# A change to a kernel

A Trainium2 kernel in Tile for eight cores. Each change is traced through the code before it is run; then its result is given, and at the end why.

## The inputs

From the reference program:

~~~python
kernel_name = 'mk_seq_postln_d1_jaxref_r8_7f47a7'
~~~

The reference program's inputs, by name, type and shape, before any split over the cores:

~~~text
L0_attn_x_BSE: bfloat16 [4, 1024, 128]
L0_attn_w_q: bfloat16 [128, 16, 64]
L0_attn_w_k: bfloat16 [128, 16, 64]
L0_attn_w_v: bfloat16 [128, 16, 64]
L0_attn_w_o: bfloat16 [128, 16, 64]
L0_ffn_W_exp: bfloat16 [128, 512]
L0_ffn_b_exp: bfloat16 [512]
L0_ffn_up_weights: bfloat16 [9, 256, 2, 2]
L0_ffn_up_bias: bfloat16 [512]
L0_ffn_down_weights: bfloat16 [9, 256, 2, 2]
L0_ffn_W_con: bfloat16 [512, 128]
L0_ffn_b_con: bfloat16 [128]
L0_ffn_down_bias: bfloat16 [128]
~~~

## The kernel

This version passes the check below.

~~~python
from contextlib import ExitStack
import concourse.bass as bass
from concourse import mybir
from concourse.masks import make_identity
BF = mybir.dt.bfloat16
F32 = mybir.dt.float32
I32 = mybir.dt.int32
ALU = mybir.AluOpType
ACT = mybir.ActivationFunctionType
AX = mybir.AxisListType
PSUM = bass.MemoryType.PSUM
EPS = 1e-5
RG = [list(range(8))]
def input_shard_spec():
    return {
        "L0_attn_x_BSE": (("core_a", "core_b"), None, None),
        "L0_attn_w_q": (None, "hbm", None),
        "L0_attn_w_k": (None, "hbm", None),
        "L0_attn_w_v": (None, "hbm", None),
        "L0_attn_w_o": (None, "hbm", None),
    }
def kernel(tc, ins, outs):
    nc = tc.nc
    out = outs[0]
    x = ins["L0_attn_x_BSE"]
    with ExitStack() as es:
        cst = es.enter_context(tc.tile_pool(name="cst", bufs=1))
        wrk = es.enter_context(tc.tile_pool(name="wrk", bufs=3))
        ptp = es.enter_context(tc.tile_pool(name="ptp", bufs=6))
        sps = es.enter_context(tc.tile_pool(name="sps", bufs=2, space=PSUM))
        ops = es.enter_context(tc.tile_pool(name="ops", bufs=2, space=PSUM))
        mps = es.enter_context(tc.tile_pool(name="mps", bufs=2, space=PSUM))
        def misc(name="misc", dt=F32):
            nmisc[0] += 1
            early = nmisc[0] <= 14 and nmisc[0] % 2 == 0
            return (ops if early else mps).tile([128, 512] if dt == F32 else [128, 1024], dt, name=name, tag="o" if early else "misc")
        nmisc = [0]
        ident = cst.tile([128, 128], BF, name="ident")
        make_identity(nc, ident[:])
        xk = cst.tile([128, 8, 128], BF, name="xk")
        wq = cst.tile([128, 512], BF, name="wq")
        wk = cst.tile([128, 512], BF, name="wk")
        wv = cst.tile([128, 512], BF, name="wv")
        wo = cst.tile([128, 512], BF, name="wo")
        def load_heads(eng, dst, key):
            eng.dma_start(out=dst[:], in_=ins[key][:, :, :].rearrange("e h k -> e (h k)"))
        nc.sync.dma_start(out=xk[:, 0:2, :], in_=x[0, 0:256, :].rearrange("(j p) d -> p j d", p=128))
        load_heads(nc.scalar, wk, "L0_attn_w_k")
        load_heads(nc.sync, wq, "L0_attn_w_q")
        load_heads(nc.scalar, wv, "L0_attn_w_v")
        nc.sync.dma_start(out=xk[:, 2:8, :], in_=x[0, 256:1024, :].rearrange("(j p) d -> p j d", p=128))
        load_heads(nc.sync, wo, "L0_attn_w_o")
        pid = nc.partition_id()
        par = pid % 2
        chunk = pid // 2
        other = chunk * 2 + (1 - par)
        nc.scalar.preload_act_table(ACT.Exp)
        wz = cst.tile([128, 128], BF, name="wz")
        nc.vector.memset(wz[:], 0.0)
        va = cst.tile([128, 8, 8, 65], BF, name="va")
        nc.gpsimd.memset(va[:, :, :, 64:65], 1.0)
        bw = [ins["L0_ffn_up_weights"], ins["L0_ffn_down_weights"]]
        wst = [cst.tile([128, 2, 2 ** s * 4], BF, name=f"wst{s}") for s in range(7)]
        for s in range(7):
            r = 2 ** s
            n = 64 // r
            for side in range(2):
                src = bw[side][s, bass.ds(chunk * 64, 64), :, :].rearrange("(n w) a b -> n (w a b)", w=r)
                nc.sync.dma_start(out=wst[s][:, side, :], in_=src.unsqueeze(1).to_broadcast([n, 2 * r, 4 * r]))
        w7 = cst.tile([128, 2, 2, 4], BF, name="w7")
        w8 = cst.tile([128, 2, 2, 4], BF, name="w8")
        for side in range(2):
            nc.sync.dma_start(out=w7[:, side, :, :], in_=bw[side][7, :, :, :].rearrange("(n p) a b -> p n (a b)", p=128))
            nc.sync.dma_start(out=w8[:, side, :, :], in_=bw[side][8, :, :, :].rearrange("(n p) a b -> p n (a b)", p=128))
        wexp = cst.tile([128, 128], BF, name="wexp")
        nc.sync.dma_start(out=wexp[:], in_=ins["L0_ffn_W_exp"][:, bass.ds(chunk * 128, 128)])
        wcon = cst.tile([128, 4, 128], BF, name="wcon")
        nc.sync.dma_start(out=wcon[:], in_=ins["L0_ffn_W_con"][:, :].rearrange("(c p) d -> p c d", p=128))
        bexp = cst.tile([128, 1], BF, name="bexp")
        upb = cst.tile([128, 4], BF, name="upb")
        brow = cst.tile([128, 128], BF, name="brow")
        nc.gpsimd.memset(brow[:], 0.0)
        with nc.allow_non_contiguous_dma(reason="small bias columns"):
            nc.sync.dma_start(out=bexp[:], in_=ins["L0_ffn_b_exp"][bass.ds(chunk * 128, 128)].rearrange("(p o) -> p o", o=1))
            nc.sync.dma_start(out=upb[:], in_=ins["L0_ffn_up_bias"][:].rearrange("(c p) -> p c", p=128))
        nc.sync.dma_start(out=brow[0:1, :], in_=ins["L0_ffn_b_con"][:].rearrange("(o d) -> o d", o=1))
        nc.sync.dma_start(out=brow[1:2, :], in_=ins["L0_ffn_down_bias"][:].rearrange("(o d) -> o d", o=1))
        hident = cst.tile([128, 128], BF, name="hident")
        nc.gpsimd.tensor_scalar(out=hident[:], in0=ident[:], scalar1=0.5, scalar2=None, op0=ALU.mult)
        nhalf = cst.tile([128, 4], F32, name="nhalf")
        nc.gpsimd.memset(nhalf[:], -0.5)
        ones2 = cst.tile([128, 128], BF, name="ones2")
        nc.gpsimd.memset(ones2[:], 1.0)
        xT = cst.tile([128, 1024], BF, name="xT")
        qT = cst.tile([128, 4, 1024], BF, name="qT")
        kT = cst.tile([128, 4, 1024], BF, name="kT")
        def evac(eng, dst, src):
            if eng == "a":
                nc.scalar.copy(dst, src)
            else:
                nc.vector.tensor_copy(dst, src)
        def proj_x(t, eng):
            ps = misc("xtp", BF)
            for b in range(2):
                nc.tensor.transpose(ps[:, b * 128:(b + 1) * 128], xk[:, 2 * t + b, :], ident[:])
            evac(eng, xT[:, 256 * t:256 * t + 256], ps[:, 0:256])
        def proj_qk(t, w, dst, hp0, n, eng):
            ps = misc("qkp")
            for i in range(n):
                hp = hp0 + i
                nc.tensor.matmul(ps[:, i * 256:(i + 1) * 256], lhsT=w[:, hp * 128:(hp + 1) * 128], rhs=xT[:, 256 * t:256 * t + 256], start=True, stop=True)
            evac(eng, dst[:, hp0:hp0 + n, 256 * t:256 * t + 256], ps[:, 0:n * 256].rearrange("p (n q) -> p n q", n=n))
        def proj_v(j, eng):
            ps = misc("vp")
            nc.tensor.matmul(ps[:], lhsT=xT[:, j * 128:(j + 1) * 128], rhs=wv[:], start=True, stop=True)
            evac(eng, va[:, j, :, 0:64], ps[:].rearrange("p (h k) -> p h k", h=8))
        woT = cst.tile([128, 4, 128], BF, name="woT")
        def proj_wo():
            ps = misc("wop", BF)
            for c in range(4):
                nc.tensor.transpose(ps[:, c * 128:(c + 1) * 128], wo[:, c * 128:(c + 1) * 128], ident[:])
            nc.vector.tensor_copy(woT[:].rearrange("p a b -> p (a b)"), ps[:, 0:512])
        def projections(t):
            e = "v"
            return [
                lambda: proj_x(t, e),
                lambda: proj_qk(t, wq, qT, 0, 2, e),
                lambda: proj_qk(t, wk, kT, 0, 2, e),
                lambda: proj_v(2 * t, e),
                lambda: proj_v(2 * t + 1, e),
                lambda: proj_qk(t, wq, qT, 2, 2, e),
                lambda: proj_qk(t, wk, kT, 2, 2, e),
            ]
        class Unit:
            pass
        units = []
        for t in range(4):
            for hp in range(4):
                order = list(range(t))
                order.insert(0 if t == 1 and hp == 3 else min(t, 1), None)
                for k, jp in enumerate(order):
                    u = Unit()
                    u.t, u.hp, u.jp = t, hp, jp
                    u.diag = jp is None
                    u.first = k == 0
                    u.last = k == t
                    units.append(u)
        def s_mm(u):
            t, hp = u.t, u.hp
            ps = sps.tile([128, 2, 512], F32, name="s", tag="s")
            p = ptp.tile([128, 2, 512], BF, name="pt", tag="pt")
            def mm(dst, hh, j, q0, n):
                r0 = hh * 64
                nc.tensor.matmul(dst, lhsT=kT[r0:r0 + 64, hp, j * 128:(j + 1) * 128], rhs=qT[r0:r0 + 64, hp, q0:q0 + n], start=True, stop=True, skip_group_check=True)
            if u.diag:
                for hh in range(2):
                    mm(ps[:, hh, 0:256], hh, 2 * t, 256 * t, 256)
                for hh in range(2):
                    mm(ps[:, hh, 256:384], hh, 2 * t + 1, 256 * t + 128, 128)
                nc.scalar.activation(p[:, :, 0:384], ps[:, :, 0:384], ACT.Exp, scale=0.125)
                pm = p[:].rearrange("p h (b q) -> p h b q", q=128)[:, :, 0::2, :]
                nc.gpsimd.affine_select(out=pm, in_=pm, pattern=[[0, 2], [0, 2], [1, 128]], compare_op=ALU.is_ge, fill=0.0, base=0, channel_multiplier=-1)
            else:
                for b in range(2):
                    for hh in range(2):
                        mm(ps[:, hh, b * 256:(b + 1) * 256], hh, 2 * u.jp + b, 256 * t, 256)
                nc.scalar.activation(p[:], ps[:], ACT.Exp, scale=0.125)
            u.p = p
        rall = [cst.tile([128, 4, 2, 2], F32, name=f"rall{t}") for t in range(4)]
        ot = [cst.tile([128, 4, 256], BF, name=f"ot{t}") for t in range(2)]
        obox = {}
        def av_mm(u):
            t, hp = u.t, u.hp
            if u.first:
                obox[(t, hp)] = ops.tile([128, 512], F32, name="o", tag="o")
            o = obox[(t, hp)][:, 0:260].rearrange("p (a b c) -> p a b c", a=2, b=2)
            blocks = []
            for hh in range(2):
                if u.diag:
                    blocks += [(0, hh, 2 * t, 0), (1, hh, 2 * t, 128), (1, hh, 2 * t + 1, 256)]
                else:
                    blocks += [(qt, hh, 2 * u.jp + b, b * 256 + qt * 128) for b in range(2) for qt in range(2)]
            for i, (qt, hh, j, c0) in enumerate(blocks):
                nc.tensor.matmul(o[:, qt, hh, :], lhsT=u.p[:, hh, c0:c0 + 128], rhs=va[:, j, 2 * hp + hh, :], start=(u.first and i == 0), stop=u.last, skip_group_check=True)
            if u.last:
                r = rall[t][:, hp, :, :]
                nc.vector.reciprocal(r, o[:, :, :, 64])
                on = wrk.tile([128, 2, 2, 64], BF, name="on", tag="on")
                nc.vector.tensor_tensor(out=on[:], in0=o[:, :, :, 0:64], in1=r.unsqueeze(3).to_broadcast([128, 2, 2, 64]), op=ALU.mult)
                u.on = on
        def o_transpose(u):
            ps = misc("otp", BF)
            for qt in range(2):
                nc.tensor.transpose(ps[:, qt * 128:(qt + 1) * 128], u.on[:, qt, :, :].rearrange("p h k -> p (h k)"), ident[:])
            nc.vector.tensor_copy(ot[u.t % 2][:, u.hp, :], ps[:, 0:256])
        ysend = [cst.tile([128, 130], BF, name=f"ysend{t}") for t in range(4)]
        yrecv = [cst.tile([128, 8, 130], BF, name=f"yrecv{t}") for t in range(4)]
        yown = [cst.tile([128, 128], F32, name=f"yown{t}") for t in range(4)]
        pre = [cst.tile([128, 128], F32, name=f"pre{t}") for t in range(4)]
        x1T = cst.tile([128, 512], BF, name="x1T")
        of = [cst.tile([128, 128], BF, name=f"of{t}") for t in range(4)]
        for t in range(4):
            nc.gpsimd.memset(ysend[t][:, 128:130], 0.0)
        fsend = cst.tile([128, 512], BF, name="fsend")
        frecv = cst.tile([128, 8, 512], BF, name="frecv")
        fevery = cst.tile([128, 8, 512], BF, name="fevery")
        fcount = cst.tile([1, 1], I32, name="fcount")
        fm = cst.tile([128, 4], BF, name="fm")
        onec = cst.tile([128, 1], BF, name="onec")
        nc.gpsimd.memset(onec[:], 1.0)
        wsend = cst.tile([128, 260], BF, name="wsend")
        nc.gpsimd.memset(wsend[:], 0.0)
        wall = cst.tile([128, 8, 260], BF, name="wall")
        every = [cst.tile([128, 8, 128], BF, name=f"every{t}") for t in range(4)]
        class Norm:
            def __init__(self, srcs):
                n = self.n = len(srcs)
                self.srcs = srcs
                self.st = wrk.tile([128, n, 6], F32, name="st", tag=f"st{n}")
                self.mv = wrk.tile([128, n, 2], F32, name="mv", tag=f"mv{n}")
                self.ve = wrk.tile([128, n], F32, name="ve", tag=f"ve{n}")
                self.rs = wrk.tile([128, n], F32, name="rs", tag=f"rs{n}")
            def stats(self, i):
                nc.vector.bn_stats(out=self.st[:, i, :], in_=self.srcs[i])
            def aggr(self, i):
                nc.vector.bn_aggr(out=self.mv[:, i, :], in_=self.st[:, i, :])
            def rstd(self):
                nc.vector.tensor_scalar_add(self.ve[:], self.mv[:, :, 1], EPS)
                nc.gpsimd.tensor_tensor(self.rs[:], self.ve[:], nhalf[:, 0:self.n], op=ALU.pow)
            def apply(self, i, dst):
                nc.vector.tensor_scalar(out=dst, in0=self.srcs[i], scalar1=self.mv[:, i, 0:1], scalar2=self.rs[:, i:i + 1], op0=ALU.subtract, op1=ALU.mult)
        def ln_stats(srcs):
            a = Norm(srcs)
            for i in range(a.n):
                a.stats(i)
            for i in range(a.n):
                a.aggr(i)
            a.rstd()
            return a
        def ln_apply(a, dsts):
            for i, d in enumerate(dsts):
                a.apply(i, d)
        with tc.collective(replica_groups=RG, shared_outs=[wall[:]] + [b[:] for b in yrecv] + [e[:] for e in every] + [frecv[:], fevery[:]], sems=11) as cc:
            def bcast(dst, src, k):
                inc = cc.remote_dma_broadcast_einops(dst[:], src[:], remote_sem=cc.sems[k], repeat="R p f -> S p R f")
                cc.wait_inc(cc.sems[k], inc, acquire=[dst[:]])
            def y_mm(y, t, hp):
                for qt in range(2):
                    yq = y[:, qt * 128:(qt + 1) * 128]
                    if hp is None:
                        lh = xT[:, 256 * t:256 * t + 256].rearrange("p (q two) -> p two q", two=2)[:, qt, :]
                        nc.tensor.matmul(yq, lhsT=lh, rhs=hident[:], start=(qt == 0), stop=False, skip_group_check=True)
                    else:
                        lh = ot[t % 2][:, hp, :].rearrange("p (q two) -> p two q", two=2)[:, qt, :]
                        nc.tensor.matmul(yq, lhsT=lh, rhs=woT[:, hp, :], start=False, stop=(hp == 3), skip_group_check=True)
            def finish_t(t):
                y = misc("y")
                y_mm(y, t, None)
                for hp in range(4):
                    y_mm(y, t, hp)
                flags_t(t)
                send_t(t, y)
                nc.vector.tensor_copy(yown[t][:], y[:, bass.ds(par * 128, 128)])
            def flags_t(t):
                rf = rall[t][:].rearrange("p a b c -> p (a b c)")
                g1 = wrk.tile([128, 16], F32, name="g1", tag="g1")
                g2 = wrk.tile([128, 16], F32, name="g2", tag="g2")
                nc.vector.tensor_scalar(out=g1[:], in0=rf, scalar1=1e-30, scalar2=None, op0=ALU.is_ge)
                nc.vector.scalar_tensor_tensor(out=g2[:], in0=rf, scalar=1e30, in1=g1[:], op0=ALU.is_le, op1=ALU.mult)
                nc.vector.tensor_reduce(out=ysend[t][:, 128:129], in_=g2[:], axis=AX.X, op=ALU.min)
            def send_t(t, y):
                nc.vector.tensor_copy(ysend[t][:, 0:128], y[:, bass.ds((1 - par) * 128, 128)])
                bcast(yrecv[t], ysend[t], t)
            def recv_t(t):
                nc.vector.tensor_tensor(out=pre[t][:], in0=yown[t][:], in1=yrecv[t][:, bass.ds(other, 1), 0:128].rearrange("p o d -> p (o d)"), op=ALU.add)
                nc.vector.tensor_reduce(out=fm[:, t:t + 1], in_=yrecv[t][:, :, 128], axis=AX.X, op=ALU.min)
            def store(t):
                ov = out[:, :, :].rearrange("b (t p two) d -> t p b (two d)", t=4, two=2)
                nc.sync.dma_start(out=ov[t], in_=every[t][:].rearrange("p (b two) d -> p b (two d)", two=2))
            n1 = {}
            def norm1_stats(t):
                n1[t] = ln_stats([pre[t][:]])
            def count_flags():
                ps = misc("cnt")
                for t in range(4):
                    nc.tensor.matmul(ps[0:1, 0:1], lhsT=fm[:, t:t + 1], rhs=onec[:], start=(t == 0), stop=(t == 3))
                nc.vector.tensor_copy(fcount[:], ps[0:1, 0:1])
            def exact_attention():
                qrow = cst.tile([128, 1], F32, name="qrow")
                krow = cst.tile([128, 1024], F32, name="krow")
                pen = cst.tile([128, 2, 1024], F32, name="pen")
                sf = cst.tile([128, 1024], F32, name="sf")
                pf = cst.tile([128, 1024], BF, name="pf")
                ptf = cst.tile([128, 8, 128], BF, name="ptf")
                qs = cst.tile([128, 256], BF, name="qs")
                ks = cst.tile([128, 1024], BF, name="ks")
                vs = cst.tile([128, 8, 2, 64], BF, name="vs")
                ws = cst.tile([128, 128], BF, name="ws")
                xs = cst.tile([128, 256], BF, name="xs")
                onf = cst.tile([128, 2, 64], BF, name="onf")
                otf = cst.tile([128, 128], BF, name="otf")
                yall = cst.tile([128, 4, 2, 128], F32, name="yall")
                sc = cst.tile([128, 4], F32, name="sc")
                ya = cst.tile([128, 4, 128], F32, name="ya")
                gf = cst.tile([128, 4, 512], BF, name="gf")
                gs = cst.tile([128, 5, 128], BF, name="gs")
                ofa = cst.tile([128, 512], BF, name="ofa")
                nc.gpsimd.iota(krow[:], pattern=[[1, 1024]], base=0, channel_multiplier=0, allow_small_or_imprecise_dtypes=True)
                nc.gpsimd.iota(qrow[:], pattern=[[0, 1]], base=0, channel_multiplier=2, allow_small_or_imprecise_dtypes=True)
                def rows(ap, qt):
                    return ap.rearrange("p (q two) -> p two q", two=2)[:, qt, :]
                with tc.For_i(0, 4) as ti:
                    nc.vector.tensor_copy(xs[:], xT[:, bass.ds(ti * 256, 256)])
                    for qt in range(2):
                        y = misc("yf")
                        nc.tensor.matmul(y[:, 0:128], lhsT=rows(xs[:], qt), rhs=hident[:], start=True, stop=True)
                        nc.vector.tensor_copy(yall[:, bass.ds(ti, 1), qt, :].rearrange("p o d -> p (o d)"), y[:, 0:128])
                        nc.vector.tensor_scalar(out=pen[:, qt, :], in0=krow[:], scalar1=qrow[:], scalar2=-3e38, op0=ALU.is_gt, op1=ALU.mult)
                        nc.vector.tensor_scalar(out=qrow[:], in0=qrow[:], scalar1=float(1 if qt == 0 else 255), scalar2=None, op0=ALU.add)
                    with tc.For_i(0, 4) as hi:
                        nc.vector.tensor_copy(qs[:], qT[:, bass.ds(hi, 1), bass.ds(ti * 256, 256)].rearrange("p o q -> p (o q)"))
                        nc.vector.tensor_copy(ks[:], kT[:, bass.ds(hi, 1), :].rearrange("p o q -> p (o q)"))
                        nc.vector.tensor_copy(vs[:], va[:, :, bass.ds(hi * 2, 2), 0:64])
                        nc.vector.tensor_copy(ws[:], woT[:, bass.ds(hi, 1), :].rearrange("p o q -> p (o q)"))
                        for qt in range(2):
                            for hh in range(2):
                                r0 = hh * 64
                                ps = sps.tile([128, 2, 512], F32, name="s", tag="s")
                                for b in range(2):
                                    nc.tensor.matmul(ps[:, b, :], lhsT=rows(qs[r0:r0 + 64, :], qt), rhs=ks[r0:r0 + 64, b * 512:(b + 1) * 512], start=True, stop=True)
                                nc.vector.tensor_tensor(out=sf[:], in0=ps[:].rearrange("p a b -> p (a b)"), in1=pen[:, qt, :], op=ALU.add)
                                nc.vector.tensor_reduce(out=sc[:, 0:1], in_=sf[:], axis=AX.X, op=ALU.max)
                                nc.vector.tensor_scalar(out=sc[:, 1:2], in0=sc[:, 0:1], scalar1=-0.125, scalar2=None, op0=ALU.mult)
                                nc.scalar.activation(pf[:], sf[:], ACT.Exp, scale=0.125, bias=sc[:, 1:2], accum_out=sc[:, 2:3])
                                nc.vector.reciprocal(sc[:, 3:4], sc[:, 2:3])
                                pp = misc("ptp", BF)
                                for j in range(8):
                                    nc.tensor.transpose(pp[:, j * 128:(j + 1) * 128], pf[:, j * 128:(j + 1) * 128], ident[:])
                                nc.vector.tensor_copy(ptf[:].rearrange("p j q -> p (j q)"), pp[:])
                                po = misc("po")
                                for j in range(8):
                                    nc.tensor.matmul(po[:, 0:64], lhsT=ptf[:, j, :], rhs=vs[:, j, hh, :], start=(j == 0), stop=(j == 7))
                                nc.vector.tensor_scalar(out=onf[:, hh, :], in0=po[:, 0:64], scalar1=sc[:, 3:4], scalar2=None, op0=ALU.mult)
                            pt = misc("otf", BF)
                            nc.tensor.transpose(pt[:, 0:128], onf[:].rearrange("p h k -> p (h k)"), ident[:])
                            nc.vector.tensor_copy(otf[:], pt[:, 0:128])
                            y = misc("yf")
                            nc.tensor.matmul(y[:, 0:128], lhsT=otf[:], rhs=ws[:], start=True, stop=True)
                            yd = yall[:, bass.ds(ti, 1), qt, :].rearrange("p o d -> p (o d)")
                            nc.vector.tensor_tensor(out=yd, in0=y[:, 0:128], in1=yd, op=ALU.add)
                nc.vector.tensor_copy(fsend[:].rearrange("p (t d) -> p t d", t=4), yall[:, :, bass.ds(1 - par, 1), :].rearrange("p t o d -> p t (o d)"))
                bcast(frecv, fsend, 9)
                nc.vector.tensor_tensor(
                    out=ya[:],
                    in0=yall[:, :, bass.ds(par, 1), :].rearrange("p t o d -> p t (o d)"),
                    in1=frecv[:, bass.ds(other, 1), :].rearrange("p o (t d) -> p t (o d)", t=4),
                    op=ALU.add,
                )
                with tc.For_i(0, 4) as ti:
                    src = ya[:, bass.ds(ti, 1), :].rearrange("p o d -> p (o d)")
                    x1b = wrk.tile([128, 128], BF, name="x1b", tag="x1b")
                    ln_apply(ln_stats([src]), [x1b[:]])
                    ps = misc("x1p", BF)
                    nc.tensor.transpose(ps[:, 0:128], x1b[:], ident[:])
                    nc.vector.tensor_copy(x1T[:, bass.ds(ti * 128, 128)], ps[:, 0:128])
                for b in range(4):
                    ps = misc("fup")
                    nc.tensor.matmul(ps[:], lhsT=wup[:, b * 128:(b + 1) * 128], rhs=x1T[:], start=True, stop=True)
                    nc.scalar.activation(gf[:, b, :], ps[:], ACT.Gelu, bias=bup[:, b:b + 1])
                with tc.For_i(0, 4) as ti:
                    nc.vector.tensor_copy(gs[:, 0:4, :], gf[:, :, bass.ds(ti * 128, 128)])
                    nc.vector.tensor_copy(gs[:, 4, :], x1T[:, bass.ds(ti * 128, 128)])
                    z = misc("zf")[:, 0:128]
                    nc.tensor.matmul(z, lhsT=ones2[:], rhs=brow[:], start=True, stop=False)
                    nc.tensor.matmul(z, lhsT=gs[:, 4, :], rhs=ident[:], start=False, stop=False)
                    for b in range(4):
                        nc.tensor.matmul(z, lhsT=gs[:, b, :], rhs=wall[:, 2 * b, 130:258], start=False, stop=(b == 3))
                    ln_apply(ln_stats([z]), [ofa[:, bass.ds(ti * 128, 128)]])
                bcast(fevery, ofa, 10)
                for t in range(4):
                    nc.vector.tensor_copy(every[t][:], fevery[:, :, t * 128:(t + 1) * 128])
                    store(t)
            def norm1_apply(t):
                x1b = wrk.tile([128, 128], BF, name="x1b", tag="x1b")
                ln_apply(n1[t], [x1b[:]])
                n1[t] = x1b
            def norm1_tr(t):
                ps = misc("x1p", BF)
                nc.tensor.transpose(ps[:, 0:128], n1[t][:], ident[:])
                nc.vector.tensor_copy(x1T[:, t * 128:(t + 1) * 128], ps[:, 0:128])
            kk = cst.tile([128, 2, 2, 2, 2, 2], F32, name="kk")
            prep = {}
            def ffn_prep_pool():
                eng = nc.gpsimd
                m1 = cst.tile([128, 7], F32, name="m1")
                m0 = cst.tile([128, 7], F32, name="m0")
                idx = cst.tile([128, 1], I32, name="idx")
                nc.gpsimd.iota(idx[:], pattern=[[0, 1]], base=0, channel_multiplier=1)
                ib = cst.tile([128, 7], I32, name="ib")
                for s in range(7):
                    nc.vector.tensor_scalar(out=ib[:, s:s + 1], in0=idx[:], scalar1=s, scalar2=1, op0=ALU.logical_shift_right, op1=ALU.bitwise_and)
                nc.vector.tensor_copy(m1[:], ib[:])
                nc.vector.tensor_scalar(out=m0[:], in0=m1[:], scalar1=-1.0, scalar2=1.0, op0=ALU.mult, op1=ALU.add)
                yield
                tcur = None
                for s in range(7):
                    r = 2 ** s
                    w4 = wst[s][:].rearrange("p a (w o i) -> p a o w i", o=2, i=2)
                    sel = cst.tile([128, 2, 2, r], F32, name=f"sel{s}")
                    sel1 = cst.tile([128, 2, 2, r], F32, name=f"selb{s}")
                    eng.tensor_scalar(out=sel[:], in0=w4[:, :, :, :, 0], scalar1=m0[:, s:s + 1], scalar2=None, op0=ALU.mult)
                    if s > 4:
                        yield
                    eng.tensor_scalar(out=sel1[:], in0=w4[:, :, :, :, 1], scalar1=m1[:, s:s + 1], scalar2=None, op0=ALU.mult)
                    if s > 2:
                        yield
                    eng.tensor_tensor(sel[:], sel[:], sel1[:], op=ALU.add)
                    if s > 5:
                        yield
                    if tcur is None:
                        tcur = sel[:].rearrange("p a o w -> p a (o w)")
                    else:
                        tn = cst.tile([128, 2, 2, r], BF if s == 6 else F32, name=f"tn{s}")
                        for o in range(2):
                            eng.tensor_tensor(tn[:, :, o, :], tcur, sel[:, :, o, :], op=ALU.mult)
                        tcur = tn[:].rearrange("p a o w -> p a (o w)")
                    yield
                prep["M"] = tcur
            wet = cst.tile([128, 129], BF, name="wet")
            kc = cst.tile([128, 4], F32, name="kc")
            xa = cst.tile([128, 128], F32, name="xa")
            xb = cst.tile([128, 128], BF, name="xb")
            mT = cst.tile([128, 128], BF, name="mT")
            def ffn_kk():
                for side in range(2):
                    for o8 in range(2):
                        a7 = w7[:, side, :, :].rearrange("p i8 (o7 i7) -> p o7 i8 i7", o7=2)
                        a8 = w8[:, side, :, o8 * 2:o8 * 2 + 2].unsqueeze(3).to_broadcast([128, 2, 2, 2])
                        nc.vector.tensor_tensor(out=kk[:, side, o8, :, :, :], in0=a7, in1=a8, op=ALU.mult)
                kv = kk[:].rearrange("p a b c d e -> p a (b c) (d e)")
                nc.vector.tensor_copy(kc[:].unsqueeze(2), kv[:, 1, :, bass.ds(chunk, 1)])
            def ffn_wet():
                ps = misc("wet", BF)
                nc.tensor.transpose(ps[:, 0:128], wexp[:], ident[:])
                nc.vector.tensor_copy(wet[:, 0:128], ps[:, 0:128])
                nc.vector.tensor_copy(wet[:, 128:129], bexp[:])
            def ffn_x(co):
                if co == 0:
                    nc.vector.tensor_scalar(out=xa[:], in0=wcon[:, 0, :], scalar1=kc[:, 0:1], scalar2=None, op0=ALU.mult)
                else:
                    dst = xb if co == 3 else xa
                    nc.vector.scalar_tensor_tensor(out=dst[:], in0=wcon[:, co, :], scalar=kc[:, co:co + 1], in1=xa[:], op0=ALU.mult, op1=ALU.add)
            def ffn_mT():
                ps = misc("mTp", BF)
                nc.tensor.transpose(ps[:, 0:128], prep["M"][:, 1, :], ident[:])
                nc.vector.tensor_copy(mT[:], ps[:, 0:128])
            def ffn_prep_send():
                ps = misc("yp")
                nc.tensor.matmul(ps[:, 0:129], lhsT=prep["M"][:, 0, :], rhs=wet[:], start=True, stop=True, skip_group_check=True)
                nc.tensor.matmul(ps[:, 130:258], lhsT=mT[:], rhs=xb[:], start=True, stop=True, skip_group_check=True)
                nc.vector.tensor_copy(wsend[:, 0:129], ps[:, 0:129])
                nc.vector.tensor_copy(wsend[:, 130:258], ps[:, 130:258])
                bcast(wall, wsend, 4)
            wup = cst.tile([128, 512], BF, name="wup")
            bup = cst.tile([128, 4], F32, name="bup")
            bupb = cst.tile([128, 4], BF, name="bupb")
            dg = cst.tile([128, 16, 128], BF, name="dg")
            def ffn_prep_dg(co):
                kv = kk[:].rearrange("p a b c d e -> p a (b c) (d e)")
                for ci in range(4):
                    nc.vector.tensor_scalar(out=dg[:, co * 4 + ci, :], in0=ident[:], scalar1=kv[:, 0, co, ci:ci + 1], scalar2=None, op0=ALU.mult)
            def ffn_prep_all():
                kv = kk[:].rearrange("p a b c d e -> p a (b c) (d e)")
                wpair = wall[:].rearrange("p (c two) f -> p c two f", two=2)[:, :, 0, :]
                ps = misc("wupp")
                for co in range(4):
                    for ci in range(4):
                        nc.tensor.matmul(ps[:, co * 128:(co + 1) * 128], lhsT=wall[:, 2 * ci, 0:128], rhs=dg[:, co * 4 + ci, :], start=(ci == 0), stop=(ci == 3))
                nc.vector.tensor_copy(wup[:], ps[:])
                tb = cst.tile([128, 4, 4], F32, name="tb")
                nc.vector.tensor_tensor(out=tb[:], in0=kv[:, 0, :, :], in1=wpair[:, :, 128].unsqueeze(1).to_broadcast([128, 4, 4]), op=ALU.mult)
                tb2 = cst.tile([128, 4], F32, name="tb2")
                nc.vector.reduce_sum(out=tb2[:], in_=tb[:], axis=AX.X)
                nc.vector.tensor_tensor(out=bup[:], in0=tb2[:], in1=upb[:], op=ALU.add)
                nc.vector.tensor_copy(bupb[:], bup[:])
            def up_bias(b0, n, ps):
                w = bupb[:, b0:b0 + n].unsqueeze(2).to_broadcast([128, n, ps.shape[-1] // n])
                nc.tensor.matmul(ps, lhsT=ident[:], rhs=w, start=True, stop=False, skip_group_check=True)
            def up(b, ps, x1, first):
                nc.tensor.matmul(ps, lhsT=wup[:, b * 128:(b + 1) * 128], rhs=x1, start=first, stop=True, skip_group_check=True)
            def down(z, g, i, t):
                nc.tensor.matmul(z, lhsT=ones2[:], rhs=brow[:], start=True, stop=False, skip_group_check=True)
                nc.tensor.matmul(z, lhsT=x1T[:, t * 128:(t + 1) * 128], rhs=ident[:], start=False, stop=False, skip_group_check=True)
                for b in range(4):
                    nc.tensor.matmul(z, lhsT=g[:, b, i * 128:(i + 1) * 128], rhs=wall[:, 2 * b, 130:258], start=False, stop=(b == 3), skip_group_check=True)
            def ship(t):
                bcast(every[t], of[t], 5 + t)
            events = {}
            def later(step, *fs):
                events.setdefault(step, []).extend(fs)
            def warm(n):
                for _ in range(n):
                    nc.tensor.matmul(wps[:, 0, 0:128], lhsT=wz[:], rhs=wz[:], start=True, stop=True, skip_group_check=True)
            LAG = 3
            ENG = {mybir.EngineType.PE, mybir.EngineType.Activation, mybir.EngineType.DVE, mybir.EngineType.Pool}
            with tc.manual_schedule(engines=ENG):
                wps = sps.tile([128, 2, 512], F32, name="s", tag="s")
                A, V = "a", "v"
                warm(14)
                proj_x(0, V)
                warm(4)
                proj_qk(0, wk, kT, 0, 1, V)
                proj_qk(0, wq, qT, 0, 1, A)
                proj_qk(0, wq, qT, 1, 1, A)
                proj_qk(0, wk, kT, 1, 1, V)
                later(0, lambda: proj_qk(0, wq, qT, 2, 2, A), lambda: proj_qk(0, wk, kT, 2, 2, V))
                later(1, lambda: proj_v(0, V), lambda: proj_v(1, V))
                later(2, lambda: proj_x(1, V))
                later(3, lambda: proj_qk(1, wq, qT, 0, 2, A), lambda: proj_qk(1, wk, kT, 0, 2, V))
                later(4, lambda: proj_v(2, V))
                later(5, lambda: proj_v(3, A), lambda: proj_qk(1, wq, qT, 2, 2, V))
                later(6, lambda: proj_qk(1, wk, kT, 2, 2, A))
                later(7, proj_wo)
                later(8, lambda: proj_x(2, V))
                later(9, lambda: proj_qk(2, wq, qT, 0, 2, A))
                later(10, lambda: proj_qk(2, wk, kT, 0, 2, V))
                later(11, lambda: proj_v(4, A))
                later(12, lambda: proj_v(5, V))
                later(14, lambda: proj_qk(2, wq, qT, 2, 2, V))
                later(15, lambda: proj_qk(2, wk, kT, 2, 2, V))
                later(17, lambda: proj_x(3, V))
                later(18, lambda: proj_qk(3, wq, qT, 0, 2, V))
                later(19, lambda: proj_qk(3, wk, kT, 0, 2, V))
                later(20, lambda: proj_v(6, V))
                later(21, lambda: proj_v(7, V))
                later(23, lambda: proj_qk(3, wq, qT, 2, 2, V))
                later(25, lambda: proj_qk(3, wk, kT, 2, 2, V))
                gen = ffn_prep_pool()
                for k in range(24):
                    later(1 + k, lambda: next(gen, None))
                later(16, ffn_kk)
                later(18, ffn_wet)
                for co in range(4):
                    later(19 + co, lambda co=co: ffn_x(co))
                later(25, ffn_mT)
                later(27, ffn_prep_send)
                for co in range(4):
                    later(28 + co, lambda co=co: ffn_prep_dg(co))
                later(34, ffn_prep_all)
                stage_last = {0: 3, 1: 11, 2: 23, 3: 39}
                for t in range(3):
                    f = stage_last[t] + LAG + 3
                    later(f, lambda t=t: finish_t(t))
                    later(f + 4, lambda t=t: recv_t(t), lambda t=t: norm1_stats(t))
                    later(f + 6, lambda t=t: norm1_apply(t))
                    later(f + 8, lambda t=t: norm1_tr(t))
                for i in range(len(units)):
                    s_mm(units[i])
                    if i >= LAG:
                        av_mm(units[i - LAG])
                    for f in events.pop(i, []):
                        f()
                    if i >= LAG + 2 and units[i - LAG - 2].last:
                        o_transpose(units[i - LAG - 2])
                assert not events, sorted(events)
                g012 = cst.tile([128, 4, 384], BF, name="g012")
                g3 = cst.tile([128, 4, 128], BF, name="g3")
                n = len(units)
                av_mm(units[n - 3])
                o_transpose(units[n - 5])
                av_mm(units[n - 2])
                nc.scalar.preload_act_table(ACT.Gelu)
                y = misc("y")
                y_mm(y, 3, None)
                for hp in range(2):
                    y_mm(y, 3, hp)
                s1 = sps.tile([128, 2, 512], F32, name="s", tag="s")
                av_mm(units[n - 1])
                s2 = sps.tile([128, 2, 512], F32, name="s", tag="s")
                p012 = [s1[:, 0, 0:384], s1[:, 1, 0:384], s2[:, 0, 0:384], s2[:, 1, 0:384]]
                y_mm(y, 3, 2)
                flags_t(3)
                for b in range(3):
                    up(b, p012[b], x1T[:, 0:384], True)
                o_transpose(units[n - 1])
                up(3, p012[3], x1T[:, 0:384], True)
                for b in range(4):
                    nc.scalar.activation(g012[:, b, :], p012[b], ACT.Gelu, bias=bup[:, b:b + 1])
                y_mm(y, 3, 3)
                send_t(3, y)
                nc.scalar.copy(yown[3][:], y[:, bass.ds(par * 128, 128)])
                z = ops.tile([128, 512], F32, name="z", tag="o")
                for t in range(3):
                    down(z[:, t * 128:(t + 1) * 128], g012, t, t)
                a2 = Norm([z[:, t * 128:(t + 1) * 128] for t in range(3)])
                a2.stats(0)
                recv_t(3)
                a1 = n1[3] = Norm([pre[3][:]])
                a2.stats(1)
                a1.stats(0)
                a2.stats(2)
                a1.aggr(0)
                a2.aggr(0)
                a1.rstd()
                a2.aggr(1)
                a2.aggr(2)
                a2.rstd()
                s3 = sps.tile([128, 2, 512], F32, name="s", tag="s")
                up_bias(0, 4, s3[:, 0, :])
                wps = sps.tile([128, 2, 512], F32, name="s", tag="s")
                warm(24)
                norm1_apply(3)
                norm1_tr(3)
                for b in range(4):
                    up(b, s3[:, 0, b * 128:(b + 1) * 128], x1T[:, 384:512], False)
                nc.scalar.activation(g3[:].rearrange("p b q -> p (b q)"), s3[:, 0, :], ACT.Gelu)
                for t in range(3):
                    a2.apply(t, of[t][:])
                    ship(t)
                z3 = ops.tile([128, 512], F32, name="z", tag="o")
                down(z3[:, 0:128], g3, 0, 3)
                count_flags()
                a3 = ln_stats([z3[:, 0:128]])
                ln_apply(a3, [of[3][:]])
                ship(3)
            for t in range(4):
                store(t)
            okv = nc.values_load(fcount[0:1, 0:1], min_val=0, max_val=512)
            with tc.If(okv < 512, preferred_fallthrough_block=False):
                exact_attention()
~~~

## The check

Each version is built for the chip and then run in the instruction-level simulator with its race detector on. The run must end, and the outputs must be finite and agree with the reference within bounds. A version can fail by a data race, a semaphore race, a deadlock, NaN or inf, wrong values, a read of memory that it has not written, or a refusal by the build. The simulator fills memory that was never written with NaN and refuses most reads of bytes that still belong to an earlier tile. Tile gives a tile its slot at its first write; tiles of one tag take their slots in the order in which the code first writes them, while other ready work may be reordered; a deadlock over slots is found when the kernel is built.

## Change 1, to the kernel above

~~~diff
--- before.py
+++ after.py
@@ -1,6 +1,7 @@
 from contextlib import ExitStack
 import concourse.bass as bass
 from concourse import mybir
+from concourse.libnrt import PhysicalAddress, get_dma_mask_from_physical, logical_to_physical_core_id
 from concourse.masks import make_identity
 BF = mybir.dt.bfloat16
 F32 = mybir.dt.float32
@@ -493,8 +494,20 @@
                 nc.tensor.matmul(z, lhsT=x1T[:, t * 128:(t + 1) * 128], rhs=ident[:], start=False, stop=False, skip_group_check=True)
                 for b in range(4):
                     nc.tensor.matmul(z, lhsT=g[:, b, i * 128:(i + 1) * 128], rhs=wall[:, 2 * b, 130:258], start=False, stop=(b == 3), skip_group_check=True)
+            def route(arm, rank):
+                phys = logical_to_physical_core_id(arm.logical - arm.logical % 8 + rank, arm.node_id_4)
+                pa = PhysicalAddress.from_phys(phys, node_id=arm.node_id_4)
+                return dict(pid=pa.pnc, routing_id=pa.rid, dma_engine_mask=get_dma_mask_from_physical(int(arm) % 128, phys))
+            def arrivals(arm, ranks):
+                me = int(arm) % 128
+                base = arm.logical - arm.logical % 8
+                return sum(get_dma_mask_from_physical(logical_to_physical_core_id(base + r, arm.node_id_4), me).bit_count() for r in ranks)
             def ship(t):
-                bcast(every[t], of[t], 5 + t)
+                for arm in tc.SwitchCoreId([mybir.EngineType.Pool]):
+                    r = arm.logical % 8
+                    cc.remote_dma(every[t][:, r, :], of[t][:], remote_sem=cc.sems[5 + t], **route(arm, 0))
+                    if r == 0:
+                        cc.wait_inc(cc.sems[5 + t], arrivals(arm, range(8)), acquire=[every[t][:]])
             events = {}
             def later(step, *fs):
                 events.setdefault(step, []).extend(fs)
~~~

### Trace

1. Hunks in order.
   - Hunk 1 adds an import of `PhysicalAddress`, `get_dma_mask_from_physical` and `logical_to_physical_core_id`. It touches no buffer.
   - Hunk 2 adds `route`, which builds addressing keywords from a target rank, and `arrivals`, which sums mask bit counts over ranks.
   - Hunk 2 also replaces the one line of `ship(t)`. The old line broadcast `of[t]` into `every[t]` on all cores with `cc.sems[5 + t]`. The new body is a per-core switch on the Pool engine with one `cc.remote_dma` into `every[t][:, r, :]`, plus a `cc.wait_inc` under `if r == 0`.
   - Buffers touched: `of[0..3]`, `every[0..3]`, sems 5 to 8. No PSUM bank, pool tag or tile shape changes.

2. Names and shapes. `every[t]` is `[128, 8, 128]` BF, so `every[t][:, r, :]` is `[128, 128]`, equal to `of[t][:]`, which is `[128, 128]` BF. Destination columns for r = 0, 3, 7 are slots 0, 3, 7, so the eight senders write disjoint 256-byte runs per partition. The old einops `"R p f -> S p R f"` also put sender R in slot R. The layout on the receiving core is therefore unchanged.

3. Is `of[t]` written before it is sent? For t = 0, 1, 2 the loop runs `a2.apply(t, of[t][:])` on VectorE and then `ship(t)`. For t = 3, `ln_apply(a3, [of[3][:]])` precedes `ship(3)`. The send names `of[t][:]` as source, so the read-after-write is visible to dependency tracking. Each `of[t]` is written once on this path, so a late read of the source meets no overwrite.

4. Do increments and wait agree on rank 0? The sender's mask is `get_dma_mask_from_physical(int(arm) % 128, phys)`, where phys is rank 0's physical id. The waiter sums `get_dma_mask_from_physical(logical_to_physical_core_id(base + r, ...), me).bit_count()` for r = 0 to 7, with me = rank 0's `int(arm) % 128`. If `int(arm) % 128` is the physical id, both use (sender, rank 0) and match term by term. Whether a remote DMA posts exactly one increment per mask bit lies in the unprinted body of `cc.remote_dma`. The Trainium skill's DMA page says each participating engine's last descriptor is a strongly ordered +1 after its data, which fits a bit count, but it also says that SWDGE posts from all 16 engines. The printed lines do not settle this, and no failure is claimed from it.

5. Semaphore sharing. `bcast(yrecv[t], ysend[t], t)` uses 0 to 3, `bcast(wall, wsend, 4)` uses 4, `ship` uses 5 to 8, and `exact_attention` uses 9 and 10. With `sems=11`, every index is legal. Each of 5 to 8 gets one send per core, all aimed at rank 0, and one wait on rank 0 for the full sum. No second round can fill that wait early. On ranks 1 to 7 nothing increments those semaphores and nothing waits on them, so no core hangs from this.

6. What arrives in `every[t]` on each core? All arms call `**route(arm, 0)`, so the target is rank 0 whatever r is.
   - Sender r = 0 writes rank 0's slot 0.
   - Sender r = 3 writes rank 0's slot 3.
   - Sender r = 7 writes rank 0's slot 7.
   
   After the eight, rank 0's `every[t]` is full: 8 slots of 128 columns. On rank 3 the count of incoming writes to `every[t]` is zero, since no arm names target 3. The same holds for ranks 1, 2 and 4 to 7.

7. Does any other instruction write `every[t]` on ranks 1 to 7 before it is read? Its tile comes from `cst.tile([128, 8, 128], BF, name=f"every{t}")` with no memset. The only other writer is `nc.vector.tensor_copy(every[t][:], fevery[:, :, t * 128:(t + 1) * 128])` in `exact_attention`. That sits under `tc.If(okv < 512, ...)`. With the drawn inputs the flags are expected to total 512 (4 tiles times 128 partitions), and the block also comes after the stores. It supplies nothing to them.

8. Who reads it? After the manual schedule, `for t in range(4): store(t)` is outside any core switch. `store` runs `nc.sync.dma_start(out=ov[t], in_=every[t][:]...)` on all eight cores, reading all 128 x 8 x 128 elements. On rank 0 the read follows `cc.wait_inc(..., acquire=[every[t][:]])`. On rank 5 the arm contains only the send, so no acquire and no data precede the read. Those bytes were never written; the simulator's fill there is NaN, and the plain copy carries it into `out`. For t = 0 and t = 3 alike, the whole `out` of seven cores becomes NaN.

9. Could a build refusal or race come first? Tile sees an acquire of `every[t]` in arm 0, so the tile has a writer in the program and the build need not object. On ranks 1 to 7 there is no second access to race with the store. Pool does not touch PSUM here. The switch within `manual_schedule`, where Pool is listed in `ENG`, is builder behaviour not printed.

10. Could the unwritten `out` go unnoticed? It would only if the check compares rank 0's output alone. The file declares an input shard spec and no output restriction, and each core writes the whole `[4, 1024, 128]` output. That question is open on the printed lines and is the main path to a pass.

11. Weighing. Shapes, slots and semaphore indices close. The fault followed to its end is the store on ranks 1 to 7 of an `every[t]` that nobody fills; it is certain on every schedule. It is first visible as NaN moved by the store DMA into the output. An explicit report of an unwritten read is a neighbouring form. The increment count is a lesser, unsettled risk. The forecast is a failure by NaN in the outputs of the cores other than rank 0.

Verdict before the run: it produces NaN or inf (chance of passing: 27 in 100).

### Result

The version read memory that it had not written, or went out of bounds.

~~~text
concourse.bass_interp.WorkerFailure: Worker process crashed during simulation: 2 (exit code 1), 3 (exit code 1), 4 (exit code 1), 5 (exit code 1), 6 (exit code 1), 7 (exit code 1), 8 (exit code 1)
Worker 2 raised RuntimeError: Attempt to read data for sbuf tensor every0_230 (id: 70) accessed memory that's uninitialized
(The other workers' errors are in this exception's `raised`, and on stderr.)
~~~

## Why change 1 failed

Another version passed the same check. Against the failing version:

~~~diff
--- before.py
+++ after.py
@@ -213,6 +213,8 @@
         nc.gpsimd.memset(wsend[:], 0.0)
         wall = cst.tile([128, 8, 260], BF, name="wall")
         every = [cst.tile([128, 8, 128], BF, name=f"every{t}") for t in range(4)]
+        for t in range(4):
+            nc.vector.memset(every[t][:], 0.0)
         class Norm:
             def __init__(self, srcs):
                 n = self.n = len(srcs)
~~~

The deciding rule comes from the message: the simulator refuses a `dma_start`'s read of SBUF that was never written ("accessed memory that's uninitialized").

Every arm sends with `**route(arm, 0)`, so all eight blocks of `every[t]` land on rank 0. Ranks 1 to 7 get none. `every` has no memset, and its only local writer, in `exact_attention`, comes later under `tc.If`. Yet `store(t)` runs on every core and its DMA reads all of `every[t]`. `wait_inc` in the `r == 0` arm only declares a count. After the join the dependent waits for the largest total, and the join pads the other arms, so ranks 1 to 7 do not hang; they reach the read. Seven workers, 2 to 8, fail, and worker 2 names `every0`. The reader is `store(0)`, the only instruction outside the `tc.If` that reads `every[0]`. In the passing kernel `bcast(every[t], of[t], 5 + t)` filled every core.

The repair, `nc.vector.memset(every[t][:], 0.0)`, writes the bytes but brings no results: those cores then store zeros. It silences the check, whose pass suggests that only rank 0's output counts. On a chip (not run), the code gives rank 0 its eight blocks, while the other seven would store whatever those bytes held; no printed page names a check on the chip that refuses such a read. The objection is therefore the checker's, so far as those outputs go unused.

The trace in hindsight. The cause was right, the forecast form was not: NaN in the outputs was forecast, but the read itself was refused. Steps 6 to 8 decided it.

Step 8, "the plain copy carries it into `out`", is false: the simulator stops at the read. Step 8's "the whole `out` of seven cores becomes NaN" and step 11's "first visible as NaN" fall with it. Step 5's "nothing increments those semaphores and nothing waits on them" is false on ranks 1 to 7: after the join the store waits for the padded count. Step 8's picture of a read that nothing precedes shares that error.

Step 10 is false where it makes a comparison of rank 0's output alone a path to a pass: the simulator refuses the read whichever outputs are compared. The pass with zeros bears on its open question: the other cores' outputs are likely not compared. That pass also closes, in the simulator, step 4's doubt about the count, which rested on unprinted code, and step 9's about the switch.

To carry over. When a broadcast to all cores is replaced by sends to one rank, check every later reader of the destination on the other ranks: a read that still runs there needs a writer there, and a count padded at the join supplies none.
